# A change to a kernel

A Trainium2 kernel in raw Bass. Each change is traced through the code before it is run; then its result is given, and at the end why.

## The inputs

The reference program's inputs, by name, type and shape:

~~~text
L0_attn_x: float32 [4, 1024, 256]
L0_attn_mask: bool [512, 512]
L0_attn_Wq: float32 [256, 256]
L0_attn_Wk: float32 [256, 256]
L0_attn_Wv: float32 [256, 256]
L0_attn_Wout: float32 [256, 256]
L0_ffn_gate_w: float32 [10, 256]
L0_ffn_gate_b: float32 [10]
L0_ffn_expert_w: float32 [8, 256, 256]
L0_ffn_expert_b: float32 [8, 256]
L1_attn_Wq: float32 [256, 256]
L1_attn_Wk: float32 [16, 256]
L1_attn_Wv: float32 [16, 256]
L1_ffn_w_freq_real: float32 [256, 256]
L1_ffn_w_freq_imag: float32 [256, 256]
L1_ffn_bias: float32 [256]
~~~

## The kernel

This version passes the check below. Parts that the changes do not touch are left out, as marked.

~~~python
from contextlib import ExitStack
import numpy as np
import concourse.bass as bass
from concourse import mybir
F32 = mybir.dt.float32
BF16 = mybir.dt.bfloat16
U32 = mybir.dt.uint32
F32R = mybir.dt.float32r
ALU = mybir.AluOpType
ACT = mybir.ActivationFunctionType
AX = mybir.AxisListType
P = 128
B, S, D, H = 4, 1024, 256, 16
DH = D // H
KC = D // P
TILES = B * S // P
CHUNK = 4
CHUNKS = TILES // CHUNK
CT = CHUNK * P
HG = 4
GROUPS = B * H // HG
GF = HG * DH
HALVES = 2 * GROUPS
HQ = S // 2
KT = S // P
QT = HQ // P
PARTS = 2
Q_PARTS = (0, 0, 1)
K_PARTS = (0, 1, 0)
ROWS = len(Q_PARTS) * DH
ROW_TILE = 64
HPS = HG // 2
VW = 32
BLOCK = 32
EXPERTS, NULLS = 8, 2
GATES = EXPERTS + NULLS
EPS = 1e-5
SCALE = DH ** -0.5
SCRATCH = 9216
def ge(engine, semaphore, value):
    if isinstance(value, int) and value <= 0:
        return
    engine.wait_ge(semaphore, value)
def ge_bare(engine, semaphore, value):
    if not isinstance(value, int):
        engine.lower_val(value)
        engine.wait_ge(semaphore, 1)
    ge(engine, semaphore, value)
class Chain:
    def __init__(self, engine, semaphore):
        self.engine, self.semaphore, self.base, self.count = engine, semaphore, 0, 0
    def then(self, instruction, bare=False):
        instruction.then_inc(self.semaphore, 1)
        self.count += 1
        (ge_bare if bare else ge)(self.engine, self.semaphore, self.base + self.count)
def chunk_loop(engine, body, first, last=CHUNKS - 1, chain=None, per_chunk=0):
# ... lines 57 to 59 left out
    before = chain.count if chain else 0
    with engine.Fori(0, loops) as J:
# ... lines 62 to 64 left out
        body(J, lead + 1)
        assert not chain or chain.count == before + 2 * per_chunk, (chain.count, before)
    if chain:
        chain.base = (loops - 1) * 2 * per_chunk
    for c in range(lead + 2 * loops, last + 1):
        body(0, c)
def on(J, u, by=0):
    return not isinstance(J, int) or 0 <= u + by < CHUNKS
class Memory:
    def __init__(self, nc, ctx):
        def sb(name, shape, dt=F32):
            return ctx.enter_context(nc.sbuf_tensor(name, shape, dt))
        self.x = sb("x_res", [P, TILES, D])
        self.z = sb("z_res", [P, GROUPS, KT, GF])
        self.v = sb("v_res", [P, GROUPS, KT, GF])
        self.mean = sb("mean_first", [P, TILES])
        self.rstd = sb("rstd_first", [P, TILES])
        self.q_stack = sb("q_stack", [P, 4, HPS, HQ], F32R)
        self.k_stack = sb("k_stack", [P, 2, HPS, S], F32R)
        self.v_group = sb("v_group", [P, 2, KT, HG, VW])
        self.scratch = sb("scratch", [P, SCRATCH])
        self.ident = sb("ident", [P, P])
# ... lines 87 to 97 left out
        self.bias = sb("bias_sb", [1, D])
        self.index = sb("index_row", [P, EXPERTS])
        self.fold = sb("fold", [P, KC, D])
        self.eps = sb("eps_col", [P, CHUNK])
# ... lines 102 to 106 left out
        self.psum = ctx.enter_context(nc.psum_tensor("psum", [P, 8, 512], F32))
class Loads:
    def __init__(self, nc, ctx):
        def sem(name):
            return ctx.enter_context(nc.semaphore(name))
        self.x_first = [sem("x_loaded0"), sem("x_loaded1")]
        self.x_rest = sem("x_loaded_rest")
        self.projection, self.dft, self.rest = sem("proj_w_loaded"), sem("dft_loaded"), sem("rest_loaded")
        self.n_projection = self.n_dft = self.n_rest = 0
def chunked(w):
    return w.rearrange("(c p) n -> p c n", p=P)
def setup(nc, m, io, loads):
    with ExitStack() as ctx:
        block = ctx.enter_context(nc.Block())
        @block.sync
        def _(sp):
            for c in range(2):
                load_x(sp, m, io, c, loads.x_first[c])
        @block.scalar
        def _(act):
            act.dma_start(m.ident[:, :], io["ident"]).then_inc(loads.projection, 16)
            for dst, name in ((m.wq0, "wq0"), (m.wk0, "wk0"), (m.wv0, "wv0")):
                act.dma_start(dst[:, :, :], chunked(io[name])).then_inc(loads.projection, 16)
            loads.n_projection = 16 * 4
        @block.vector
        def _(dve):
            dve.memset(m.eps[:, :], EPS)
            dve.memset(m.minus_half[:, :], -0.5)
            dve.memset(m.minus_one[:, :], -1.0)
            dve.memset(m.ones[:, :], 1.0)
            dve.memset(m.zeros[:, :], 0.0)
            dve.memset(m.minus_max[:, :, :], 0.0)
            dve.memset(m.k_stack[32:64, :, :, :].bitcast(F32), 1.0)
        @block.gpsimd
        def _(pool):
            pool.memset(m.k_stack[96:128, :, :, :].bitcast(F32), 1.0)
def load_x(sp, m, io, c, semaphore):
    x_view = io["x"].rearrange("(t p) d -> p t d", p=P)
    sp.dma_start(m.x[:, c * CHUNK:(c + 1) * CHUNK, :], x_view[:, c * CHUNK:(c + 1) * CHUNK, :]).then_inc(semaphore, 16)
def load_later_weights(sp, m, io, loads):
# ... lines 147 to 149 left out
    rest = [(m.gate_b[:, :], io["gate_b"]), (m.bias[:, :], io["bias"]),
            (m.index[:, :], io["index"]), (m.expert_b[:, :], io["expert_b"])]
    for dst, name in ((m.wout, "wout"), (m.wq1, "wq1"), (m.wk1, "wk1"), (m.wv1, "wv1"), (m.gate_w, "gate_w")):
        rest.append((dst[:, :, :], chunked(io[name])))
# ... lines 154 to 158 left out
class Stacks:
    EARLY_HALVES = 2
    def __init__(self, nc, ctx, m, layer, q_dram, k_dram):
        self.m, self.shared, self.q_dram, self.k_dram = m, layer == 1, q_dram, k_dram
        self.q_loaded = [ctx.enter_context(nc.semaphore(f"q_loaded{i}_{layer}")) for i in range(4)]
        self.k_loaded = [ctx.enter_context(nc.semaphore(f"k_loaded{i}_{layer}")) for i in range(2)]
        self.stored = [ctx.enter_context(nc.semaphore(f"{name}_stored_{layer}")) for name in "qk"]
    def of_group(self, dram, g):
        b, hg = g // (GROUPS // B), g % (GROUPS // B)
        return dram[bass.ds(b, 1), :, bass.ds(hg * GF, GF), :].rearrange("o s (i j d) t -> d (o s) j i t", i=HPS, j=2)
    def load_q(self, sp, J, r):
        slot, qh = r % 4, r % 2
        src = self.of_group(self.q_dram, 2 * J + r // 2)[:, :, :, :, qh * HQ:(qh + 1) * HQ]
        for side in range(2):
            for j, part in enumerate(Q_PARTS):
                at = side * ROW_TILE + j * DH
                sp.dma_start(self.m.q_stack[at:at + DH, slot, :, :].bitcast(F32),
                             src[:, part, side, :, :]).then_inc(self.q_loaded[slot], 16)
    def load_k(self, sp, J, r):
        slot = r % 2
        if self.shared:
            b = (2 * J + r) // (GROUPS // B)
            src = self.k_dram[bass.ds(b, 1), :, :, :].rearrange("o s (h d) t -> d (o s) h t", h=1)
        else:
            src = self.of_group(self.k_dram, 2 * J + r)
        for side in range(2):
            for j, part in enumerate(K_PARTS):
                if self.shared:
                    one = src[:, part, :, :].to_broadcast([DH, HPS, S])
                else:
                    one = src[:, part, side, :, :]
                at = side * ROW_TILE + j * DH
                sp.dma_start(self.m.k_stack[at:at + DH, slot, :, :].bitcast(F32), one).then_inc(self.k_loaded[slot], 16)
def dft_views(m):
    flat = m.z[:, :, :, :].rearrange("p g t n -> p (g t n)")
    W = KC * D
    return [flat[:, i * W:(i + 1) * W].rearrange("p (c n) -> p c n", c=KC) for i in range(7)]
def projection(nc, m, ctx, layer, stacks, io, loads=None):
    shared = layer == 1
    wq, wk, wv = (m.wq1, m.wk1, m.wv1) if shared else (m.wq0, m.wk0, m.wv0)
    KB = 1 if shared else KC
    KR = DH if shared else P
    VN = DH if shared else D
    XT_BANK, Q_BANK, K_BANK, V_BANK = 0, 2, 4, 6
    def sem(name):
        return ctx.enter_context(nc.semaphore(f"{name}_{layer}"))
# ... lines 205 to 212 left out
    def cut(start, words):
        return m.scratch[:, start:start + words]
    W = CHUNK * D
# ... lines 216 to 220 left out
    bn = ctx.enter_context(nc.sbuf_tensor(f"bn_{layer}", [P, CHUNK, 6], F32))
    mv = ctx.enter_context(nc.sbuf_tensor(f"mv_{layer}", [P, 2, CHUNK, 2], F32))
    var = ctx.enter_context(nc.sbuf_tensor(f"var_{layer}", [P, CHUNK], F32))
    rstd = ctx.enter_context(nc.sbuf_tensor(f"rstd_{layer}", [P, 2, CHUNK], F32))
    dve_chain, pool_chain = Chain(nc.vector, dve_steps), Chain(nc.gpsimd, pool_steps)
    EARLY = 2 if shared else 0
    blocks, rows = (KC, KB), (P, KR)
    banks = (Q_BANK, K_BANK)
    def in_psum(i):
        return m.psum[0:rows[i], banks[i]:banks[i] + blocks[i], :]
    def at(J, u):
        return 2 * J + u, u % 2, J + u // 2, u % 2
# ... lines 233 to 261 left out
        def body(J, u):
            if not on(J, u, 2):
                return
            c, nxt = 2 * J + u, u % 2
            pool.wait_ge(stats_ready, c + 3)
            pool_chain.then(pool.tensor_tensor(var[:, :], mv[:, nxt, :, 1], m.eps[:, :], ALU.add))
            pool.tensor_tensor(rstd[:, nxt, :], var[:, :], m.minus_half[:, :], ALU.pow).then_inc(rstd_ready, 1)
# ... lines 269 to 276 left out
    def vector(dve, part="rest"):
        def body(J, u):
# ... lines 279 to 290 left out
            if on(J, u, 2):
# ... lines 292 to 296 left out
                for t in range(CHUNK):
                    ins = dve.bn_stats(bn[:, t, :], m.x[:, bass.ds((c + 2) * CHUNK + t, 1), :])
                dve_chain.then(ins, bare=True)
                for t in range(CHUNK):
                    ins = dve.bn_aggr(mv[:, u % 2, t, :], bn[:, t, :])
# ... lines 302 to 304 left out
            for i in range(2):
                r = slice(0, rows[i])
                dve.wait_ge(high[i], c + 1)
                dve.tensor_tensor(parts[i][r, 1, 0:blocks[i], :], in_psum(i),
# ... lines 309 to 313 left out
    def scalar(act):
        def take_high(i, c):
            act.wait_ge(full[i], c + 1)
            ge(act, stored[i], 16 * c)
            r = slice(0, rows[i])
            act.copy(parts[i][r, 0, 0:blocks[i], :], in_psum(i)).then_inc(high[i], 1)
        def body(J, u):
# ... lines 321 to 341 left out
    def tensor(pe):
        def body(J, u):
            c, par, _, _ = at(J, u)
            nxt = (u + 1) % 2
            if on(J, u):
                pe.wait_ge(xt_ready, c + 1)
                for i, w in enumerate((wq, wk)):
                    ge(pe, low[i], c)
                    for blk in range(blocks[i]):
                        for k in range(KC):
                            ins = pe.matmul(m.psum[0:rows[i], banks[i] + blk, :],
                                            w[:, k, blk * P:blk * P + rows[i]], xt[par][:, k, :],
                                            start=(k == 0), stop=(k == KC - 1))
                    ins.then_inc(full[i], 1)
# ... lines 356 to 378 left out
            def _(pool):
                gpsimd(pool)
            @block.tensor
            def _(pe):
                tensor(pe)
            @block.scalar
            def _(act):
                scalar(act)
            @block.vector
            def _(dve):
                vector(dve)
            @block.sync
            def _(sp):
                sync(sp)
    return {"gpsimd": gpsimd, "vector": vector, "run": run}
def attention(nc, m, layer, stacks, nxt, max_dram, loads=None):
    shared = layer == 1
    S_BANK, ST_BANK, ST_BANKS, PV_BANK = 0, 4, 3, 7
    P_SLOTS = 4
    UNITS = HG * QT
    SIDE = UNITS // 2
    MAX_LOADS = 16 * 2 * PARTS
    HEAD_AT = (1, 3, 0, 2)
    with ExitStack() as ctx:
        def sem(name):
            return ctx.enter_context(nc.semaphore(f"{name}_{layer}"))
        q_loaded, k_loaded = stacks.q_loaded, stacks.k_loaded
        v_ready = sem("v_ready")
        item_full, item_done = sem("item_full"), sem("item_done")
        max_loaded = [sem(f"max_loaded{i}") for i in range(2)]
        st_full, exp_done, pv_done = sem("st_full"), sem("exp_done"), sem("pv_done")
        zt_ready = sem("zt_ready")
        dve_steps = sem("dve_steps_att")
        max_turned, max_high, max_split = sem("max_turned"), sem("max_high"), sem("max_split")
        max_stored = sem("max_stored")
        probs = [m.scratch[:, i * HG * HQ:(i + 1) * HG * HQ].rearrange("p (h q) -> p h q", h=HG)
                 for i in range(P_SLOTS)]
        off = P_SLOTS * HG * HQ
        zt = [m.scratch[:, off + i * HQ:off + (i + 1) * HQ] for i in range(2)]
        turned = ctx.enter_context(nc.sbuf_tensor(f"turned_{layer}", [P, 2, BLOCK], F32))
        max_parts = ctx.enter_context(nc.sbuf_tensor(f"max_parts_{layer}", [P, 2, PARTS, BLOCK], F32R))
        inverse = ctx.enter_context(nc.sbuf_tensor(f"inverse_{layer}", [P, 2, UNITS], F32))
        transforms, scaled, folded = sem("transforms"), sem("scaled"), sem("folded")
        if loads:
            cos, sin, minus_cos, w_real, w_imag, a_t, nb_t = dft_views(m)
            FOLD_BANKS = (ST_BANK, ST_BANK + 1, ST_BANK + 2)
        def fold_step(pe, k):
            which, j, i, kc = k // 8, k // 4 % 2, k // 2 % 2, k % 2
            pairs = (((w_real, cos), (w_imag, sin)), ((w_real, sin), (w_imag, minus_cos)), ((a_t, cos), (nb_t, sin)))
            left, right = pairs[which][i]
            if k == 0:
                pe.wait_ge(loads.dft, loads.n_dft)
            if k == 16:
                pe.wait_ge(scaled, 2)
            ins = pe.matmul(m.psum[:, FOLD_BANKS[which], j * D:(j + 1) * D], left[:, kc, j * P:(j + 1) * P],
                            right[:, kc, :], start=(i == 0 and kc == 0), stop=(i == 1 and kc == KC - 1))
            if k % 8 == 7:
                ins.then_inc(transforms, 1)
        def fold_copies(act):
            for i, (dst, scale) in enumerate(((a_t, 1.0 / D), (nb_t, 1.0 / D), (m.fold[:, :, :], 1.0))):
                act.wait_ge(transforms, i + 1)
                act.activation(dst, m.psum[:, FOLD_BANKS[i], :].rearrange("p (c n) -> p c n", c=KC), ACT.Copy,
                               scale=scale).then_inc(scaled if i < 2 else folded, 1)
        def items(n):
            out = []
            for s in range(KT):
                second = s < KT // 2
                half = n + 1 if second else n + 2
                if 0 <= half < HALVES:
                    out += [(s, "unit", SIDE * side + QT * second + s % QT) for side in range(2)]
                if s == 2 and 0 <= n - 1 < HALVES:
                    out.append((s, "out", None))
            return out
        FIRST, LAST = -2, HALVES
        LOOP_FROM, PER = 1, 4
        LOOPS = (HALVES - 2 - LOOP_FROM) // PER
        starts, k = {}, 0
        for n in range(FIRST, LAST + 1):
            starts[n] = k
            k += len(items(n))
        FULL = len(items(LOOP_FROM))
        def start_of(J, r):
            return starts[r] if isinstance(J, int) else J * (PER * FULL) + starts[r]
        def loop(engine, period, chain=None, per_period=0):
            for n in range(FIRST, LOOP_FROM):
                period(0, n)
            before = chain.count if chain else 0
            with engine.Fori(0, LOOPS) as J:
                if chain:
                    chain.base, chain.count = J * (PER * per_period), before
                for r in range(LOOP_FROM, LOOP_FROM + PER):
                    period(J, r)
                assert not chain or chain.count == before + PER * per_period
            if chain:
                chain.base = (LOOPS - 1) * PER * per_period
            for n in range(LOOP_FROM + PER * LOOPS, LAST + 1):
                period(0, n)
        def ring(J, r):
            base = start_of(J, r)
            shape = items(r)
            return [(s, kind, unit, base + i, (starts[r] + i) % 2) for i, (s, kind, unit) in enumerate(shape)]
        def out_at(r):
            return [i for i, it in enumerate(items(r)) if it[1] == "out"][0]
        block = ctx.enter_context(nc.Block())
        @block.sync
        def _(sp):
            def period(J, r):
                n = PER * J + r
                static = isinstance(J, int)
                ge(sp, st_full, n * KT * HG)
                if r == FIRST:
                    stacks.load_k(sp, 0, 1)
                if not static or stacks.EARLY_HALVES <= n + 3 < HALVES:
                    stacks.load_q(sp, J, r + 3)
                if r % 2 == 0 and (not static or (n >= 2 and n // 2 + 1 < GROUPS)):
                    stacks.load_k(sp, J, r // 2 + 1)
                if not static or 0 <= n + 1 < HALVES:
                    nxt = (r + 1) % 2
                    sp.wait_ge(max_split, n + 2)
                    sp.dma_start(max_dram[nxt, :, :, :].rearrange("s k c -> k s c"),
                                 max_parts[:, nxt, :, :].bitcast(F32)).then_inc(max_stored, 16)
                    sp.wait_ge(max_stored, 16 * (n + 2))
                    for side in (1, 0):
                        for part in range(PARTS):
                            row = side * ROW_TILE + ROWS + part
                            dst = m.q_stack[row:row + 1, (r + 1) % 4, :, :].bitcast(F32)
                            src = max_dram[nxt, part, :, :].rearrange("(b u) c -> u b c", u=BLOCK)
                            sp.dma_start(dst.rearrange("o h (t b c) -> o (h t) b c", t=QT, c=BLOCK),
                                         src[side * SIDE:(side + 1) * SIDE, :, :]).then_inc(max_loaded[nxt], 16)
            for i in range(2):
                sp.wait_ge(stacks.stored[i], 16 * CHUNKS)
            loop(sp, period)
        @block.gpsimd
        def _(pool):
            def v_copy(J, g):
                if shared:
                    b = (2 * J + g) // (GROUPS // B)
                    src = m.v[:, bass.ds(b * (GROUPS // B), 1), :, 0:DH].rearrange("p o t (h d) -> p (o t) h d", h=1)
                    src = src.to_broadcast([P, KT, HG, DH])
                else:
                    src = m.v[:, bass.ds(2 * J + g, 1), :, :].rearrange("p o t (h d) -> p (o t) h d", h=HG)
                pool.tensor_copy(m.v_group[:, g % 2, :, :, 0:DH], src).then_inc(v_ready, 1)
            def period(J, r):
                n = PER * J + r
                static = isinstance(J, int)
                if r % 2 == 0 and (not static or (n >= 2 and n // 2 + 1 < GROUPS)):
                    pool.wait_ge(pv_done, n * KT)
                    v_copy(J, r // 2 + 1)
                if not static or 0 <= n + 1 < HALVES:
                    par = (r + 1) % 2
                    ge(pool, max_loaded[par], MAX_LOADS * (2 * J + (r + 1) // 2))
                    pool.wait_ge(max_turned, n + 2)
                    new = turned[:, par, :]
                    high, low = (max_parts[:, par, i, :] for i in range(PARTS))
                    pool.tensor_tensor(high, new, m.zeros[:, :], ALU.add).then_inc(max_high, 1)
                    pool.wait_ge(max_high, n + 2)
                    pool.tensor_tensor(low, new, high.bitcast(F32), ALU.subtract).then_inc(max_split, 1)
            v_copy(0, 0)
            v_copy(0, 1)
            loop(pool, period)
            nxt["gpsimd"](pool, "early")
        @block.tensor
        def _(pe):
            def unit_half(J, unit, index, slot, half_r, kh):
                side, pair, t = unit // SIDE, unit // QT % HPS, unit % QT
                if kh == 0:
                    ge(pe, item_done, index - 1)
                if unit == 0 and kh == 0:
                    pe.wait_ge(q_loaded[half_r % 4], 96 * (J + half_r // 4 + 1))
                    pe.wait_ge(k_loaded[half_r // 2 % 2], 96 * (J + half_r // 4 + 1))
                rows = slice(side * ROW_TILE, side * ROW_TILE + ROWS)
                ins = pe.matmul(m.psum[:, S_BANK + 2 * slot + kh, :],
                                m.q_stack[rows, half_r % 4, pair, t * P:(t + 1) * P],
                                m.k_stack[rows, half_r // 2 % 2, pair, kh * 512:(kh + 1) * 512],
                                start=True, stop=True)
                if kh == 1:
                    ins.then_inc(item_full, 1)
            def out_item(J, r, index, slot, half_r):
                ge(pe, item_done, index - 1)
                pe.wait_ge(zt_ready, PER * J + r)
                for t in range(QT):
                    ins = pe.transpose(m.psum[:, S_BANK + 2 * slot, t * P:(t + 1) * P],
                                       zt[half_r % 2][:, t * P:(t + 1) * P], m.ident[:, :])
                ins.then_inc(item_full, 1)
            def pv(J, r, s):
                n = PER * J + r
                pe.wait_ge(exp_done, n * (KT * HG) + HG * (s + 1))
                if s == 0:
                    pe.wait_ge(v_ready, n // 2 + 1 if isinstance(J, int) else 2 * J + r // 2 + 1)
                    ge(pe, zt_ready, n)
                for h in range(HG):
                    ins = pe.matmul(m.psum[h * VW:(h + 1) * VW, PV_BANK, :], m.v_group[:, r // 2 % 2, s, h, :],
                                    probs[s % P_SLOTS][:, h, :], start=(s == 0), stop=(s == KT - 1),
                                    tile_position=(0, h * VW))
                ins.then_inc(pv_done, 1)
            def st(J, r, s, at):
                n = PER * J + r
                i, h = s * HG + at, HEAD_AT[at]
                if loads and r == 0 and i == 0:
                    pe.wait_ge(folded, 1)
                if i == 0:
                    pe.wait_ge(max_loaded[r % 2], MAX_LOADS * (2 * J + r // 2 + 1))
                last = i - ST_BANKS if i >= ST_BANKS else {0: -2, 1: -1, 2: -3}[i]
                ge(pe, exp_done, n * (KT * HG) + last + 1)
                rows = slice(h % 2 * ROW_TILE, h % 2 * ROW_TILE + ROWS + PARTS)
                pe.matmul(m.psum[:, ST_BANK + i % ST_BANKS, :],
                          m.k_stack[rows, r // 2 % 2, h // 2, s * P:(s + 1) * P],
                          m.q_stack[rows, r % 4, h // 2, :], start=True, stop=True).then_inc(st_full, 1)
            def period(J, r):
                on = 0 <= r < HALVES
                todo = ring(J, r)
                for s in range(KT):
                    here = [x for x in todo if x[0] == s]
                    half_r = r + 1 if s < KT // 2 else r + 2
                    units = [x for x in here if x[1] == "unit"]
                    for side in range(2):
                        for kh in range(2):
                            if units:
                                _, _, unit, index, slot = units[side]
                                unit_half(J, unit, index, slot, half_r, kh)
                            if on:
                                st(J, r, s, 2 * side + kh)
                        if units and loads and r < 0:
                            fold_step(pe, UNITS * half_r + SIDE * (s < KT // 2) + 2 * (s % QT) + side)
                    if s >= 1 and on:
                        pv(J, r, s - 1)
                    if s == 0 and 0 <= r - 1 < HALVES:
                        pv(J, r - 1, KT - 1)
                    for _, kind, unit, index, slot in here:
                        if kind == "out":
                            out_item(J, r, index, slot, r - 1)
                    if not shared and r == HALVES - 1 and s == 4:
                        assert starts[r] % 2 == 0
                        pe.wait_ge(item_done, starts[r] + 1)
                        nxt["tensor"](pe, "turn")
                    if not shared and r == HALVES - 1 and s == 6:
                        nxt["tensor"](pe, "product")
            loop(pe, period)
        @block.scalar
        def _(act):
            if loads:
                fold_copies(act)
            def take_out(J, r):
                n = PER * J + r
                act.wait_ge(pv_done, n * KT)
                if not (isinstance(J, int) and n - 3 < 0):
                    act.wait_ge(item_done, start_of(J, r) - 2 * FULL + out_at(LOOP_FROM) + 1
                                if not isinstance(J, int) else starts[n - 2] + out_at(n - 2) + 1)
                act.copy(zt[(r - 1) % 2], m.psum[:, PV_BANK, :]).then_inc(zt_ready, 1)
            def period(J, r):
                n = PER * J + r
                if not 0 <= r < HALVES:
                    if r == HALVES:
                        take_out(J, r)
                        nxt["scalar"](act, "x1")
                    return
                for s in range(KT):
                    ge(act, pv_done, n * KT + s - P_SLOTS + 1)
                    for at, h in enumerate(HEAD_AT):
                        i = s * HG + at
                        act.wait_ge(st_full, n * (KT * HG) + i + 1)
                        act.activation(probs[s % P_SLOTS][:, h, :], m.psum[:, ST_BANK + i % ST_BANKS, :], ACT.Exp,
                                       scale=SCALE).then_inc(exp_done, 1)
                        if s == 1 and at == 0 and r - 1 >= 0:
                            take_out(J, r)
                    if not shared and r == HALVES - 1 and s == 5:
                        nxt["scalar"](act, "turned")
                    if shared and r == HALVES - 2 and s == 3:
                        nxt["scalar"](act, "z")
                if not shared and r == HALVES - 1:
                    nxt["scalar"](act, "u")
            loop(act, period)
        @block.vector
        def _(dve):
            chain = Chain(dve, dve_steps)
            def period(J, r):
                if shared and r == HALVES - 1:
                    nxt["vector"](dve, -2)
                if not shared and r == HALVES:
                    nxt["vector"](dve, "early")
                for s, kind, unit, index, slot in ring(J, r):
                    banks = m.psum[:, S_BANK + 2 * slot:S_BANK + 2 * slot + 2, :]
                    dve.wait_ge(item_full, index + 1)
                    if kind == "unit":
                        par = (r + 1 if s < KT // 2 else r + 2) % 2
                        n = PER * J + r
                        dve.tensor_reduce(m.minus_max[:, par, unit:unit + 1], banks, AX.XY, ALU.max,
                                          negate=True).then_inc(item_done, 1)
                        if unit == UNITS - 1:
                            dve.wait_ge(item_done, index + 1)
                            ge(dve, max_split, n)
                            dve.transpose(turned[:, par, :], m.minus_max[:, par, :]).then_inc(max_turned, 1)
                    else:
                        sums = banks[:, 0, :].rearrange("p (g w) -> p g w", w=VW)
                        par = (r - 1) % 2
                        chain.then(dve.reciprocal(inverse[:, par, :], sums[:, :, DH]))
                        qh = (r - 1) % 2
                        g = 2 * J + (r - 1) // 2
                        dst = m.z[:, bass.ds(g, 1), qh * QT:(qh + 1) * QT, :].rearrange(
                            "p o t (h d) -> p (o t h) d", d=DH)
                        inv = inverse[:, par, :].rearrange("p (g o) -> p g o", o=1).to_broadcast([P, UNITS, DH])
                        dve.tensor_tensor(dst, sums[:, :, 0:DH], inv, ALU.mult).then_inc(item_done, 1)
                    if shared and r == HALVES - 3 and s == 5 and unit >= SIDE:
                        nxt["vector"](dve, -3)
            loop(dve, period, chain, 1)
def mixture(nc, m, ctx):
    ZT_BANK, U_BANK, XT_BANK, GATE_BANK, E_BANK = 0, 1, 2, 3, 4
    PAIRS = TILES // 2
    SETS = EXPERTS // 2
    W = 2 * D
    NEXT_AT = {PAIRS - 2: -2, PAIRS - 1: -1}
    GATE_STEP = 16
    def sem(name):
        return ctx.enter_context(nc.semaphore(f"mix_{name}"))
    zs_ready, zt_full, zt_ready, u_full, u_ready = (
        sem("zs_ready"), sem("zt_full"), sem("zt_ready"), sem("u_full"), sem("u_ready"))
    u_stats, u_rstd, x1_stats, x1_rstd = sem("u_stats"), sem("u_rstd"), sem("x1_stats"), sem("x1_rstd")
    xln_ready, xt_full, xt_ready = sem("xln_ready"), sem("xt_full"), sem("xt_ready")
    gate_full, shifted, exps_ready, weights_ready = (
        sem("gate_full"), sem("shifted"), sem("exps_ready"), sem("weights_ready"))
    wt_full, wt_ready, bias_full, bias_ready = sem("wt_full"), sem("wt_ready"), sem("bias_full"), sem("bias_ready")
    set_full, set_read, even_added = sem("set_full"), sem("set_read"), sem("even_added")
    first_shift, first_normal, u_normal, u_added, y_normal, y_added = (
        sem("first_shift"), sem("first_normal"), sem("u_normal"), sem("u_added"), sem("y_normal"), sem("y_added"))
    y_stats, y_rstd = sem("y_stats"), sem("y_rstd")
    dve_steps, pool_steps = sem("dve_steps"), sem("pool_steps")
    def by_tile(memory, start):
        return memory[:, start * W:(start + 1) * W].rearrange("p (t d) -> p t d", t=2)
    def by_chunk(memory, start):
        return memory[:, start * W:(start + 1) * W].rearrange("p (c t q) -> p c t q", c=KC, t=2)
    free = m.v[:, :, :, :].rearrange("p g t n -> p (g t n)")
    zs, xln = [by_tile(free, 0), by_tile(free, 1)], [by_tile(free, 2), by_tile(free, 3)]
    zt = [by_chunk(free, 4), by_chunk(free, 5)]
    u, un, first_ln = (by_tile(free, i) for i in range(6, 9))
    xt = [by_chunk(m.scratch, 0), by_chunk(m.scratch, 1)]
    even, odd, y, yn = (by_tile(m.scratch, i) for i in range(2, 6))
    y_bias = [by_tile(m.scratch, 6), by_tile(m.scratch, 7)]
    def sb(name, shape, dt=F32):
        return ctx.enter_context(nc.sbuf_tensor(f"mix_{name}", shape, dt))
    bn = [sb(f"bn{i}", [P, 2, 6]) for i in range(3)]
    mv = [sb(f"mv{i}", [P, 2, 2]) for i in range(3)]
    var = [sb(f"var{i}", [P, 2]) for i in range(3)]
    rstd = [sb(f"rstd{i}", [P, 2]) for i in range(3)]
    minus_mean = [sb(f"minus_mean{i}", [P, 2]) for i in range(3)]
    shift = [sb(f"shift{i}", [P, 2]) for i in range(3)]
    logits, top_logits = sb("logits", [P, 2, GATES]), sb("top_logits", [P, 2, 8])
    exps, exps_sum, inverse = sb("exps", [P, 2, GATES]), sb("exps_sum", [P, 2]), sb("inverse", [P, 2])
    gates, top, where = sb("gates", [P, 2, GATES]), sb("top", [P, 2, 8]), sb("where", [P, 2, 8], U32)
    index, real, kept, share = (sb(name, [P, 2, 2]) for name in ("index", "real", "kept", "share"))
    total = sb("total", [P, 2])
    picks = sb("picks", [P, 2, 2, EXPERTS])
    weights = sb("weights", [P, 2, 2, EXPERTS])
    wt = by_tile(m.scratch, 8)[0:EXPERTS, :, :].rearrange("e a (t q) -> e a t q", t=2)
    dve_chain, pool_chain = Chain(nc.vector, dve_steps), Chain(nc.gpsimd, pool_steps)
    def over(ap, n):
        return ap.rearrange("p (a o) -> p a o", o=1).to_broadcast([ap.shape[0], ap.shape[1], n])
    def loop(engine, body, first, chain=None, per_pair=0):
        lead, loops = 2, (PAIRS - 6) // 2
        for p in range(first, lead):
            body(0, p)
        before = chain.count if chain else 0
        with engine.Fori(lead // 2, lead // 2 + loops) as J:
            if chain:
                chain.base, chain.count = (J - lead // 2) * (2 * per_pair), before
            body(J, 0)
            body(J, 1)
            assert not chain or chain.count == before + 2 * per_pair, (chain.count, before)
        if chain:
            chain.base = (loops - 1) * 2 * per_pair
        for p in range(lead + 2 * loops, PAIRS + 1):
            body(0, p)
    def on(J, r, by):
        return not isinstance(J, int) or 0 <= r + by < PAIRS
    def gpsimd(pool, part="rest", follow=None):
        def take_rstd(k, stats, ready, count):
            pool.wait_ge(stats, count)
            ge(pool, ready, count - 1)
            pool.tensor_tensor(minus_mean[k][:, :], mv[k][:, :, 0], m.minus_one[:, 0:2], ALU.mult)
            pool_chain.then(pool.tensor_tensor(var[k][:, :], mv[k][:, :, 1], m.eps[:, 0:2], ALU.add))
            pool_chain.then(pool.tensor_tensor(rstd[k][:, :], var[k][:, :], m.minus_half[:, 0:2], ALU.pow))
            pool.tensor_tensor(shift[k][:, :], minus_mean[k][:, :], rstd[k][:, :], ALU.mult).then_inc(ready, 1)
        def body(J, r):
            p = 2 * J + r
            if on(J, r, -1):
                take_rstd(1, y_stats, y_rstd, p)
            if on(J, r, 3):
                pair = p + 3
                b, qt = pair // (KT // 2), pair % (KT // 2) * 2
                ge(pool, zt_full, pair - 1)
                for t in range(2):
                    src = m.z[:, bass.ds(b * (GROUPS // B), GROUPS // B), bass.ds(qt + t, 1), :]
                    ins = pool.tensor_copy(zs[(r + 3) % 2][:, t, :].rearrange("p (g n) -> p g n", g=GROUPS // B),
                                           src.rearrange("p g o n -> p g (o n)"))
                ins.then_inc(zs_ready, 1)
            if on(J, r, 2):
                take_rstd(0, u_stats, u_rstd, p + 3)
                take_rstd(2, x1_stats, x1_rstd, p + 3)
            if on(J, r, -1):
                pool.wait_ge(y_normal, p)
                last = m.x[:, bass.ds(2 * (p - 1), 2), :]
                pool.tensor_tensor(last, last, yn, ALU.add).then_inc(y_added, 1)
            if isinstance(J, int) and p in NEXT_AT:
                follow["gpsimd"](pool, NEXT_AT[p])
        if part == "early":
            body(0, -3)
            body(0, -2)
        else:
            loop(pool, body, -1, pool_chain, 6)
    def tensor(pe, part="rest"):
        def experts(p, par, t, sets):
            for s in sets:
                use = 2 * SETS * p + SETS * t + s
                ge(pe, set_read, use - SETS + 1)
                for half in range(2):
                    for k in range(KC):
                        ins = pe.matmul(m.psum[:, E_BANK + s, half * D:(half + 1) * D], xt[par][:, k, t, :],
                                        m.expert_w[:, k, 2 * s + half, :], start=(k == 0), stop=(k == KC - 1))
                ins.then_inc(set_full, 1)
        def turn(bank, src):
            for k in range(KC):
                for t in range(2):
                    ins = pe.transpose(m.psum[:, bank, (2 * k + t) * P:(2 * k + t + 1) * P],
                                       src[:, t, k * P:(k + 1) * P], m.ident[:, :])
            return ins
        def turn_z(p, par):
            pe.wait_ge(zs_ready, p + 3)
            ge(pe, zt_ready, p + 2)
            turn(ZT_BANK, zs[par]).then_inc(zt_full, 1)
        def product_u(p, par):
            pe.wait_ge(zt_ready, p + 3)
            ge(pe, u_ready, p + 2)
            for t in range(2):
                for k in range(KC):
                    ins = pe.matmul(m.psum[:, U_BANK, t * D:(t + 1) * D], zt[par][:, k, t, :], m.wout[:, k, :],
                                    start=(k == 0), stop=(k == KC - 1))
            ins.then_inc(u_full, 1)
        def body(J, r):
# ... lines 816 to 851 left out
            if on(J, r, 1):
                pe.wait_ge(wt_ready, p + 2)
                for t in range(2):
                    ins = pe.matmul(m.psum[:, XT_BANK, t * D:(t + 1) * D], wt[:, nxt, t, :], m.expert_b[:, :],
                                    start=True, stop=True)
                ins.then_inc(bias_full, 1)
            if on(J, r, 0):
# ... lines 859 to 866 left out
        def flat(ap):
            return ap.rearrange("p a b c -> p (a b c)") if len(ap.shape) == 4 else ap.rearrange("p a b -> p (a b)")
        def normalise(k, out, src):
            for t in range(2):
                ins = act.activation(out[:, t, :], src(t), ACT.Identity, scale=rstd[k][:, t:t + 1],
                                     bias=shift[k][:, t:t + 1])
            return ins
        def x_tile(tile):
            return m.x[:, bass.ds(tile, 1), :].rearrange("p o d -> p (o d)")
        def first_norm(p):
            ge_bare(act, u_ready, p + 2)
            for t in range(2):
                tile = 2 * p + 4 + t
                ins = act.activation(first_ln[:, t, :], x_tile(tile), ACT.Identity,
                                     scale=m.rstd[:, bass.ds(tile, 1)], bias=m.mean[:, bass.ds(tile, 1)])
            ins.then_inc(first_normal, 1)
        def copy_zt(p, par):
            act.wait_ge(zt_full, p + 3)
            ge(act, u_full, p + 1)
            act.copy(flat(zt[par]), m.psum[:, ZT_BANK, :]).then_inc(zt_ready, 1)
        def u_norm(p):
            act.wait_ge(u_rstd, p + 3)
            ge(act, u_added, p + 2)
            normalise(0, un, lambda t: u[:, t, :]).then_inc(u_normal, 1)
        def x1_norm(p, par):
            ge_bare(act, x1_rstd, p + 3)
            ge(act, xt_full, p + 1)
            normalise(2, xln[par], lambda t: x_tile(2 * p + 4 + t)).then_inc(xln_ready, 1)
# ... lines 895 to 933 left out
    def vector(dve, part="rest", follow=None):
        step = dve_chain.then
        def x_pair(pair):
            return m.x[:, bass.ds(2 * pair, 2), :]
        def statistics(k, src, done):
            dve.bn_stats(bn[k][:, 0, :], src(0))
            step(dve.bn_stats(bn[k][:, 1, :], src(1)), bare=True)
            dve.bn_aggr(mv[k][:, 0, :], bn[k][:, 0, :])
            dve.bn_aggr(mv[k][:, 1, :], bn[k][:, 1, :]).then_inc(done, 1)
        def gate_logits(p):
            dve.wait_ge(gate_full, p + 2)
            new = m.psum[:, GATE_BANK, 0:2 * GATE_STEP].rearrange("p (t n) -> p t n", t=2)[:, :, 0:GATES]
            gate_b = m.gate_b[:, :].rearrange("p (o n) -> p o n", o=1).to_broadcast([P, 2, GATES])
            step(dve.tensor_tensor(logits[:, :, :], new, gate_b, ALU.add), bare=True)
            dve.max(top_logits[:, 0, :], logits[:, 0, :])
            step(dve.max(top_logits[:, 1, :], logits[:, 1, :]))
            dve.tensor_tensor(logits[:, :, :], logits[:, :, :], over(top_logits[:, :, 0], GATES),
                              ALU.subtract).then_inc(shifted, 1)
        def gate_weights(p, nxt):
            dve.wait_ge(exps_ready, p + 2)
            step(dve.tensor_reduce(exps_sum[:, :], exps[:, :, :], AX.X, ALU.add))
            step(dve.reciprocal(inverse[:, :], exps_sum[:, :]))
            step(dve.tensor_tensor(gates[:, :, :], exps[:, :, :], over(inverse[:, :], GATES), ALU.mult), bare=True)
            dve.max(top[:, 0, :], gates[:, 0, :])
            step(dve.max(top[:, 1, :], gates[:, 1, :]), bare=True)
            dve.max_index(where[:, 0, :], top[:, 0, :], gates[:, 0, :])
            step(dve.max_index(where[:, 1, :], top[:, 1, :], gates[:, 1, :]))
            step(dve.tensor_copy(index[:, :, :], where[:, :, 0:2]))
            step(dve.tensor_scalar(real[:, :, :], index[:, :, :], float(EXPERTS), None, ALU.is_lt))
            step(dve.tensor_tensor(kept[:, :, :], top[:, :, 0:2], real[:, :, :], ALU.mult))
            step(dve.tensor_reduce(total[:, :], kept[:, :, :], AX.X, ALU.add))
# ... lines 965 to 968 left out
            picks_flat = picks[:, :, :, :].rearrange("p t j e -> p (t j) e")
            experts = m.index[:, :].rearrange("p (o e) -> p o e", o=1).to_broadcast([P, 4, EXPERTS])
            step(dve.tensor_tensor(picks_flat, experts, over(index[:, :, :].rearrange("p t j -> p (t j)"), EXPERTS),
                                   ALU.is_equal))
            step(dve.tensor_tensor(picks_flat, picks_flat, over(share[:, :, :].rearrange("p t j -> p (t j)"), EXPERTS),
# ... lines 974 to 998 left out
        def body(J, r):
# ... lines 1000 to 1029 left out
            if now:
# ... lines 1031 to 1033 left out
                ge(dve, y_normal, p)
                step(dve.tensor_tensor(y, even, odd, ALU.add), bare=True)
                statistics(1, lambda t: y[:, t, :], y_stats)
        if part == "early":
# ... lines 1038 to 1045 left out
            def _(pool):
                gpsimd(pool, follow=follow)
            @block.tensor
            def _(pe):
                tensor(pe)
            @block.scalar
            def _(act):
                scalar(act)
            @block.vector
            def _(dve):
                vector(dve, follow=follow)
    return {"gpsimd": gpsimd, "tensor": tensor, "scalar": scalar, "vector": vector, "run": run}
def spectral(nc, m, ctx, out):
    XT_BANK, Y_BANK = 0, 4
    def sem(name):
        return ctx.enter_context(nc.semaphore(f"spec_{name}"))
# ... lines 1062 to 1069 left out
    W = CHUNK * D
    def tiles(memory, i):
        return memory[:, i * W:(i + 1) * W].rearrange("p (t d) -> p t d", t=CHUNK)
# ... lines 1073 to 1076 left out
    def sb(name, shape):
        return ctx.enter_context(nc.sbuf_tensor(f"spec_{name}", shape, F32))
# ... lines 1079 to 1084 left out
    LAST = CHUNKS
    dve_chain, pool_chain = Chain(nc.vector, dve_steps), Chain(nc.gpsimd, pool_steps)
    def is_last(J, u):
        return isinstance(J, int) and 2 * J + u == LAST
    def gpsimd(pool, part="rest"):
        def take_rstd(k, par, stats, ready, count):
            pool.wait_ge(stats, count)
            if isinstance(count, int):
                ge(pool, ready, count - 1)
            pool.tensor_tensor(minus_mean[k][:, :], mv[k][:, par, :, 0], m.minus_one[:, :], ALU.mult)
            pool_chain.then(pool.tensor_tensor(var[k][:, :], mv[k][:, par, :, 1], m.eps[:, :], ALU.add))
            pool_chain.then(pool.tensor_tensor(rstd[k][:, par, :], var[k][:, :], m.minus_half[:, :], ALU.pow))
            pool.tensor_tensor(shift[k][:, par, :], minus_mean[k][:, :], rstd[k][:, par, :],
                               ALU.mult).then_inc(ready, 1)
# ... lines 1099 to 1116 left out
    def tensor(pe, part="rest"):
        def body(J, u):
            c = 2 * J + u
            def product(t):
                dst = m.psum[:, Y_BANK + 2 * (u % 2) + t // 2, (t % 2) * D:(t % 2 + 1) * D]
                for k in range(KC):
                    pe.matmul(dst, xt[u % 2][:, k, t * P:(t + 1) * P], m.fold[:, k, :],
                              start=(k == 0), stop=False)
                return pe.matmul(dst, m.ones[:, :], m.bias[:, :], start=False, stop=True)
            if on(J, u):
                pe.wait_ge(xt_ready, c + 1)
# ... lines 1128 to 1141 left out
        def normalise(k, par, out, src):
            for t in range(CHUNK):
                ins = act.activation(out(t), src(t), ACT.Identity, scale=rstd[k][:, par, t:t + 1],
                                     bias=shift[k][:, par, t:t + 1])
            return ins
        def by_group(ap):
            return ap.rearrange("p (g n) -> p g n", g=GROUPS // B)
        def z_norm(J, u):
            c = 2 * J + u
            if on(J, u, 2):
                b, qt = J + (u + 2) // 2, u % 2 * CHUNK
                act.wait_ge(z_rstd, c + 3)
                ge(act, x_added, c + 2)
                normalise(0, u % 2, lambda t: by_group(zn[:, t, :]),
                          lambda t: m.z[:, bass.ds(b * (GROUPS // B), GROUPS // B), qt + t, :]
                          ).then_inc(z_normal, 1)
        def x_norm(J, u):
            c = 2 * J + u
            if on(J, u, 1):
                act.wait_ge(x_rstd, c + 2)
                ge(act, xt_full, c + 1)
                normalise(1, (u + 1) % 2, lambda t: xln[:, t, :],
                          lambda t: m.x[:, bass.ds((c + 1) * CHUNK + t, 1), :].rearrange("p o d -> p (o d)")
                          ).then_inc(xln_ready, 1)
        def copy_xt(J, u):
            c = 2 * J + u
            if on(J, u, 1):
                act.wait_ge(xt_full, c + 2)
                ge(act, y_full, c)
                act.copy(xt[(u + 1) % 2], m.psum[:, XT_BANK:XT_BANK + 2, :]).then_inc(xt_ready, 1)
        def body(J, u):
            c = 2 * J + u
            z_norm(J, u)
            x_norm(J, u)
            if on(J, u, -1):
                old = (u + 1) % 2
                act.wait_ge(y_rstd, c)
                bank = Y_BANK + 2 * old
                normalise(2, old, lambda t: yn[old][:, t, :],
                          lambda t: m.psum[:, bank + t // 2, (t % 2) * D:(t % 2 + 1) * D]).then_inc(y_normal, 1)
            copy_xt(J, u)
# ... lines 1183 to 1190 left out
    def vector(dve, part="rest"):
        def statistics(k, par, src, done):
            for t in range(CHUNK):
                ins = dve.bn_stats(bn[k][:, t, :], src(t))
            dve_chain.then(ins, bare=True)
            for t in range(CHUNK):
                ins = dve.bn_aggr(mv[k][:, par, t, :], bn[k][:, t, :])
            ins.then_inc(done, 1)
# ... lines 1199 to 1226 left out
    def sync(sp, part="rest"):
        out_view = out.rearrange("(c t p) d -> c p t d", p=P, t=CHUNK)
        def body(J, u):
            if not on(J, u, -1):
                return
            c = 2 * J + u
            sp.wait_ge(res_ready, c)
            sp.dma_start(out_view[bass.ds(c - 1, 1), :, :, :].rearrange("o p t d -> p (o t) d"),
                         m.x[:, bass.ds((c - 1) * CHUNK, CHUNK), :]).then_inc(stored, 16)
        chunk_loop(sp, body, 0, LAST)
        sp.wait_ge(stored, 16 * CHUNKS)
# ... lines 1238 to 1240 left out
            def _(pool):
                gpsimd(pool)
            @block.tensor
            def _(pe):
                tensor(pe)
            @block.scalar
            def _(act):
                scalar(act)
            @block.vector
            def _(dve):
                vector(dve)
            @block.sync
            def _(sp):
                sync(sp)
    return {"gpsimd": gpsimd, "scalar": scalar, "vector": vector, "run": run}
def build(nc, io, out):
    q_dram = [nc.dram_tensor(f"q_parts{i}", [B, PARTS, D, S], F32).ap() for i in range(2)]
    k_dram = [nc.dram_tensor("k_parts0", [B, PARTS, D, S], F32).ap(),
              nc.dram_tensor("k_parts1", [B, PARTS, DH, S], F32).ap()]
    max_dram = nc.dram_tensor("max_parts", [2, PARTS, P, BLOCK], F32).ap()
    with ExitStack() as ctx:
        m = Memory(nc, ctx)
        loads = Loads(nc, ctx)
# ... lines 1264 to 1277 left out
def constants():
    n = np.arange(D)
    angle = 2.0 * np.pi * (np.outer(n, n) % D) / D
    return {
        "dft_cos": np.cos(angle).astype(np.float32),
        "dft_sin": np.sin(angle).astype(np.float32),
        "dft_minus_cos": (-np.cos(angle)).astype(np.float32),
        "ident": np.eye(P, dtype=np.float32),
        "index": np.broadcast_to(np.arange(EXPERTS, dtype=np.float32), (P, EXPERTS)).copy(),
    }
def kernel(L0_attn_x, L0_attn_mask, L0_attn_Wq, L0_attn_Wk, L0_attn_Wv, L0_attn_Wout, L0_ffn_gate_w, L0_ffn_gate_b,
# ... lines 1289 to 1304 left out
    for name, a in arrays.items():
        a = np.ascontiguousarray(a)
        feed[f"in_{name}"] = a
        io[name] = nc.dram_tensor(f"in_{name}", a.shape, mybir.dt.from_np(a.dtype), kind="ExternalInput").ap()
    out = nc.dram_tensor("out", (B * S, D), F32, kind="ExternalOutput").ap()
# ... lines 1310 to 1313 left out
~~~

## The check

Each version is built for the chip and then run in the instruction-level simulator with its race detector on. The run must end, and the outputs must be finite and agree with the reference within bounds. A version can fail by a data race, a semaphore race, a deadlock, NaN or inf, wrong values, a read of memory that it has not written, or a refusal by the build. The simulator fills memory that was never written with NaN and refuses most reads of bytes that still belong to an earlier tile.

## Change 1, to the kernel above

~~~diff
--- before.py
+++ after.py
@@ -584,6 +584,20 @@
                 pe.matmul(m.psum[:, ST_BANK + i % ST_BANKS, :],
                           m.k_stack[rows, r // 2 % 2, h // 2, s * P:(s + 1) * P],
                           m.q_stack[rows, r % 4, h // 2, :], start=True, stop=True).then_inc(st_full, 1)
+            def fill(J, r, s, units, half_r):
+                for kh in range(2):
+                    for _, _, unit, index, slot in units:
+                        unit_half(J, unit, index, slot, half_r, kh)
+                if units and loads:
+                    for side in range(2):
+                        fold_step(pe, UNITS * half_r + SIDE * (s < KT // 2) + 2 * (s % QT) + side)
+            def keep_busy(r, s, side, kh):
+                if r == HALVES - 2 and s == KT // 2 and side == 0 and kh == 0:
+                    assert starts[HALVES - 1] % 2 == 0
+                    pe.wait_ge(item_done, starts[HALVES - 1])
+                rows = slice(side * ROW_TILE, side * ROW_TILE + ROWS)
+                pe.matmul(m.psum[:, S_BANK + 2 + kh, :], m.q_stack[rows, r % 4, 0, 0:P],
+                          m.k_stack[rows, r // 2 % 2, 0, kh * 512:(kh + 1) * 512], start=True, stop=True)
             def period(J, r):
                 on = 0 <= r < HALVES
                 todo = ring(J, r)
@@ -591,15 +605,16 @@
                     here = [x for x in todo if x[0] == s]
                     half_r = r + 1 if s < KT // 2 else r + 2
                     units = [x for x in here if x[1] == "unit"]
-                    for side in range(2):
+                    if not on:
+                        fill(J, r, s, units, half_r)
+                    for side in range(2 if on else 0):
                         for kh in range(2):
                             if units:
                                 _, _, unit, index, slot = units[side]
                                 unit_half(J, unit, index, slot, half_r, kh)
-                            if on:
-                                st(J, r, s, 2 * side + kh)
-                        if units and loads and r < 0:
-                            fold_step(pe, UNITS * half_r + SIDE * (s < KT // 2) + 2 * (s % QT) + side)
+                            else:
+                                keep_busy(r, s, side, kh)
+                            st(J, r, s, 2 * side + kh)
                     if s >= 1 and on:
                         pv(J, r, s - 1)
                     if s == 0 and 0 <= r - 1 < HALVES:
~~~

### Trace

1. The hunks in order.
- Hunk 1 adds `fill`, which issues `unit_half` with `kh` outside and the two sides inside, then two `fold_step` calls.
- Hunk 1 also adds `keep_busy`: one wait on `item_done`, and a matmul from `q_stack` and `k_stack` into PSUM banks `S_BANK + 2 + kh`, that is 2 and 3, with no increment.
- Hunk 2 makes periods outside 0..HALVES-1 call `fill`. Inside that range, `keep_busy` runs wherever `units` is empty, and `st` always runs.

2. Constants: GROUPS = 16, HALVES = 32, KT = 8, QT = 4, UNITS = 16, SIDE = 8, ROWS = 48. LOOPS = (32 - 2 - 1)//4 = 7, so the hardware loop covers n = 1..28 and n = 29..32 are static with J = 0. `items` gives 8 at -2, 16 at -1, 16 at 0, 17 for 1..29, 9 at 30, 1 at 31 and 1 at 32. Hence starts: 0, 8, 24, 40, ..., starts[30] = 40 + 17·29 = 533, starts[31] = 542, starts[32] = 543.

3. Where does `keep_busy` run? Inside the loop both halves r+1 and r+2 exist, so `units` is never empty. At n = 30 half 32 is missing for s = 4..7; at n = 31 no units exist for s = 0..7. That makes 12 values of s, four matmuls each, all with static r. The first call is r = 30, s = 4, side 0, kh 0, which meets the wait condition. `assert starts[HALVES - 1] % 2 == 0` holds with 542.

4. Does `fill` deadlock? At r = -2, s = 4 the indices are 0 and 1. Both `ge(pe, item_done, index - 1)` are skipped. At s = 5 the indices are 2 and 3, waiting for 1 and 2. Items 0 and 1 had both their `item_full` increments at s = 4. In general side 1 waits for the item before side 0's item, which is already full. `item_full` still rises for side 0 and then side 1, since the increments sit in the kh = 1 pass. No cycle.

5. Are fill's loads covered? `if unit == 0 and kh == 0` puts the `q_loaded` and `k_loaded` waits in side 0's first call, ahead of side 1 on the same queue. The two sides use slots (index)%2, so for kh = 0 they write banks 0 and 2, and for kh = 1 banks 1 and 3. No bank is shared between sides.

6. Fold steps: at r = -2 k runs 0..7; at r = -1 it runs 8..15 and then 16..23, in the same order as before. The waits at k = 0 and k = 16 remain. The fold groups use banks 4..6 and `st` does not start there until `folded` at r = 0. This hunk closes.

7. Can the new wait at n = 30 hang? It asks for item_done 542, i.e. items 0..541. Items 533..541 are issued in s = 0..3, with item 539 the output item at s = 2. Item 541 is unit 15; the vector engine executes `.then_inc(item_done, 1)` on its reduction before it waits on `max_split` for the transpose. The output item needs zt_ready 30, which the scalar engine gives after pv_done 240; `pv(J, 29, 7)` is issued at period 30, s = 0. Everything needed precedes the wait on the tensor queue, so it is met.

8. Is a vector read of banks 2 and 3 still open? Item 541 has slot 1, and its completed read is counted in 542. Item 542 is the output at n = 31, s = 2, slot 0, bank 0. Item 543 is slot 1, bank 2, but it is issued in period 32 after every `keep_busy`. Its transposes overwrite the filler result before the vector engine reads it, with the scalar copy and `zt_ready` wait in between. No filler value is consumed.

9. Does the next stage use banks 2 and 3 early? The printed mixture helpers `turn_z` and `product_u` write banks 0 and 1. The exact calls of `tensor(pe, part)` and `scalar` are partly left out. Their names match those helpers, and no printed line shows XT_BANK 2 or GATE_BANK 3 touched before period 32. The spectral start at r = 30 and 31 is a z normalisation and vector statistics, whose printed scalar part reads `m.z`, not PSUM.

10. Are the filler operands valid? Half 30 sits in q slot 2 and half 31 in slot 3, both already waited for by their unit 0. Group 15 sits in k slot 1. `load_q` stops at n + 3 < 32 and `load_k` at n//2 + 1 < 16, so neither slot is rewritten. Max rows are 48, 49, 112 and 113, outside rows 0..47 and 64..111. Shapes are [48,128] and [48,512] F32R into 512 fp32 columns, one bank, the same form as `unit_half`.

11. Is the filler ordered against other tensor writes? For one s the queue is:
- keep_busy(0,0), rows 0..47, bank 2; st at 0, head 1, rows 64..113
- keep_busy(0,1), rows 0..47, bank 3; st at 1, head 3, rows 64..113
- keep_busy(1,0), rows 64..111, bank 2; st at 2, head 0, rows 0..49
- keep_busy(1,1), rows 64..111, bank 3; st at 3, head 2, rows 0..49

So bank 2 is written over all 128 partitions from row tile 0, and then from row tile 64. Bank 3 likewise.

12. Which wait lies between the first and fifth instructions? `st` at i + 1 waits for the exp of i - 2 only, which was fed by an `st` issued before keep_busy(0,0). `keep_busy` has no increment and its only wait occurred once, earlier. The same holds from keep_busy(0,1) to keep_busy(1,1): `st` at i + 2 waits for the exp of i - 1. No semaphore orders either pair.

13. Is queue order enough? The Trainium skill's "TensorE: Matmul & The Clock Gate" says matmuls start and end in program order, though different row tiles overlap. Its "PSUM — Partial Sum Buffer" page says different row tiles cannot access one bank at once, leaves the synchronisation to software, and reports a collision error for two such writes in one bank and quadrant. Intervening 512-column matmuls make physical overlap unlikely, but they are no synchronisation.

14. Does the surrounding code rely on the same thing? `unit_half` gives the two sides different slots and reuses a slot only after `item_done`. `st` returns to a bank only after the exp that read it. Thus those row-tiled bank reuses carry a completion wait, and the filler is the exception.

15. Weighing. Deadlock, bad operands and wrong output close by steps 4, 7, 8 and 10. What remains is banks 2 and 3 written from row tiles 0 and 64 without a wait, first met at n = 30, s = 4. A race detector that treats row tiles as concurrent should report it as a PSUM bank conflict; one that accepts tensor queue order would let the version pass. The forecast is the conflict, with considerable doubt about that treatment.

Verdict before the run: it fails with a data race (chance of passing: 45 in 100).

### Result

The version failed with a data race.

~~~text
PsumBankConflict: PSUM bank conflict (core 0): PE WRITE(psum) and the earlier PE WRITE(psum) both use PSUM bank 2, partitions 0-31, and nothing orders them: the earlier instruction is PE instruction #3309 and engine PE is only synchronized with PE instructions through #3303. PSUM collision: two Tensor Engine matmuls from different row tiles (stationary operands at SBUF partitions 0 and 64, tiling mode 64x128) write the same PSUM bank quadrant (partitions 0-127 and 0-127) without ordering. The PE array runs different row tiles of one tiling mode concurrently; on trn2 this is NRT error 1004 (PSUM_COLLISION) at 4 or more fp32 columns per matmul and silently wrong sums at 1-2 columns.
Prior Instruction I-2838 :  PE Matmult wait:S[item_done_0]>=542 out=[dt.float32@psum_set+1024:[[4096, 128], [1, 512]]] in=[dt.float32r@k_stack_set+2048:[[4096, 48], [1, 512]], dt.float32r@q_stack_set+2048:[[4096, 48], [1, 128]]] start_tensor_calc=True stop_tensor_calc=True tile_size=(64, 128) tile_position=(0, 0) 
Current Instruction I-2844 :  PE Matmult out=[dt.float32@psum_set+1024:[[4096, 128], [1, 512]]] in=[dt.float32r@k_stack_set+264192:[[4096, 48], [1, 512]], dt.float32r@q_stack_set+264192:[[4096, 48], [1, 128]]] start_tensor_calc=True stop_tensor_calc=True tile_size=(64, 128) tile_position=(64, 0) 
~~~

## Trying a fix

Steps 11 and 12 found it: `I-2838` is `keep_busy` side 0, kh 0 and `I-2844` is side 1, kh 0, both bank 2, from row tiles 0 and 64. Bank 3 has the same slip. Choosing the bank by `side` separates the row tiles without another wait.

~~~diff
--- before.py
+++ after.py
@@ -597,5 +597,5 @@
                     pe.wait_ge(item_done, starts[HALVES - 1])
                 rows = slice(side * ROW_TILE, side * ROW_TILE + ROWS)
-                pe.matmul(m.psum[:, S_BANK + 2 + kh, :], m.q_stack[rows, r % 4, 0, 0:P],
+                pe.matmul(m.psum[:, S_BANK + 2 + side, :], m.q_stack[rows, r % 4, 0, 0:P],
                           m.k_stack[rows, r // 2 % 2, 0, kh * 512:(kh + 1) * 512], start=True, stop=True)
             def period(J, r):
~~~

Bank 2 now receives filler only from row tile 0 and bank 3 only from row tile 64, in every s of periods 30 and 31. The wait for 542 still covers the last vector read of both banks. Item 543 reuses bank 2 after `zt_ready`, which follows later `pv` matmuls. No count or operand changes. The remaining risk is an early mixture call in left-out lines that touches these banks, which is unlikely. Chance of passing: 90 in 100.

The patched version passed the check.

The pass confirms that giving each row tile its own filler bank removes the reported conflict; the patched version was not run on a chip. The patch cures the fault, keeps every filler matmul and adds no wait. The forecast's "in every s of periods 30 and 31" is false: at 30 the filler runs only for s = 4..7. Its doubt about the mixture rests on left-out lines.

## Why change 1 failed

Two row tiles of one tiling mode may not write one PSUM bank quadrant at once, and software must order them: so say the message and the Trainium skill's PSUM page. Before the change, `unit_half` gave each side its own slot and reused it only after `item_done`.

On a chip the rule is real, but two 512-column `st` matmuls, both on row tile 64, precede the second write. Whether the pair would ever overlap is not settled; not run.

The trace in hindsight. Steps 11 and 12 decided it, and their order and waits hold on recounting, as do 533, 542 and 543.

Step 9 is false in "The spectral start at r = 30 and 31": `nxt["vector"](dve, -3)` is called at `r == HALVES - 3`, that is 29. Step 9 also rested on left-out lines for when the next stage uses banks 2 and 3.

Step 13's "make physical overlap unlikely" is a guess that neither result tests. The first result settles the doubt of step 15: the checker does not accept tensor queue order between row tiles of one tiling mode that write the same PSUM bank quadrant. The patched version passes without a new wait, since queue order is enough within one row tile.

To carry over. When a change adds matmuls that alternate between row tiles of one tiling mode, list the PSUM bank, the quadrants written and the start partition of the stationary operand of each in queue order, and look for a completion wait or an explicit drain wherever a bank quadrant passes from one of these row tiles to another, even if nobody reads the result.
